# A change to a kernel

A Trainium2 kernel in raw Bass. Each change is traced through the code before it is run; then its result is given, and at the end why.

## The inputs

The reference program's inputs, by name, type and shape:

~~~text
x: float32 [8, 512, 256]
ctx_1024: float32 [8, 512, 256]
mask_1x1xSxS2_bk0: bool [1, 1, 512, 512]
L0_attn_Wq_down: float32 [256, 1024]
L0_attn_Wk_down: float32 [256, 1024]
L0_attn_Wv_down: float32 [256, 1024]
L0_attn_Wq_up_c: float32 [64, 8]
L0_attn_Wq_up_e: float32 [64, 8]
L0_attn_Wk_up_c: float32 [64, 8]
L0_attn_Wk_up_e: float32 [64, 8]
L0_attn_Wv_up: float32 [64, 16]
L0_attn_Wc: float32 [256, 256]
L0_xattn_w_q: float32 [256, 256]
L0_xattn_b_q: float32 [256]
L0_xattn_w_k: float32 [256, 256]
L0_xattn_b_k: float32 [256]
L0_xattn_w_v: float32 [256, 256]
L0_xattn_b_v: float32 [256]
L0_xattn_w_o: float32 [256, 256]
L0_xattn_b_o: float32 [256]
L0_ffn_router_w: float32 [256, 8]
L0_ffn_router_b: float32 [8]
L0_ffn_w1: float32 [8, 256, 1024]
L0_ffn_b1: float32 [8, 1024]
L0_ffn_w2: float32 [8, 1024, 256]
L0_ffn_b2: float32 [8, 256]
~~~

## The kernel

This version passes the check below. Parts that the changes do not touch are left out, as marked.

~~~python
import concourse.bass as bass
from concourse import mybir
from contextlib import ExitStack
F32 = mybir.dt.float32
F32R = mybir.dt.float32r
BF16 = mybir.dt.bfloat16
I32 = mybir.dt.int32
U8 = mybir.dt.uint8
ALU = mybir.AluOpType
ACT = mybir.ActivationFunctionType
AX = mybir.AxisListType
P = 128
B, S, C = 8, 512, 256
H, DH = 16, 16
LAT = 64
TT = S // P
KT = C // P
GROUPS, GH = 4, 4
PAIRS = H // 2
TURNS = 2 * B
NG = TURNS * GROUPS
SPAN = 16 * GROUPS
KEY_ROW = 3
SHIFT_ROW = 63
P1_ROWS = 63
ST_ROWS = 64
VW = DH + 1
VROW = H * VW + 16
BIG = float(2 ** 30)
EPS = 1e-5
E_N, DFF, CAP = 8, 1024, 512
NT = B * TT
NTOK = B * S
ROW = C + E_N
AHEAD = 13
ORDER = {"pv": 0, "st": 1, "p1": 2}
M_KINDS = ("xt", "qk", "v", "mt", "og", "ot", "y", "xt3", "lg", "bo")
def is_cross(t):
    return t >= B
def turned_by_vector(s):
    return s[0] == "qk" and s[1] == 0 and s[3] == 1
def pooled(s):
    return s[0] == "qk" and (not is_cross(s[1]) or s[2] == 0) and not turned_by_vector(s)
def high_first(s):
    return s[0] in ("xt", "ot") or (s[0] == "qk" and is_cross(s[1]) and s[2] == 1) or by_scalar(s)
def by_scalar(s):
    return s[0] == "xt3" or (s[0] in ("qk", "v") and is_cross(s[1]) and (s[0] == "v" or s[2] == 0))
def second_reader(s):
    return high_first(s) and not by_scalar(s)
def program():
    at = {}
    def put(u, *step):
        at.setdefault(u, []).append(step)
# ... lines 54 to 70 left out
        far, near, own, after = (SPAN * (t + i) for i in (-2, -1, 0, 1))
# ... lines 72 to 116 left out
def ordinals(steps, of):
    place = {}
    for s in steps:
        if of(s):
            place[s] = len(place)
    return place
STEPS = program()
M = ordinals(STEPS, lambda s: s[0] in M_KINDS)
BY_M = sorted(M, key=M.get)
HI = ordinals(STEPS, high_first)
FREED = ordinals([s[1:] if s[0] == "rest" else s for s in STEPS if not (s[0] in M_KINDS and second_reader(s))],
                 lambda s: s[0] in M_KINDS and not by_scalar(s))
PO = ordinals(STEPS, pooled)
def attention(nc, x_in, x1, x_out, table, dram, ident, identb, logits):
    ctx = ExitStack()
    with ctx:
        def sb(n, shape, dt):
            return ctx.enter_context(nc.sbuf_tensor(n, shape, dt))
        def sem(n):
            return ctx.enter_context(nc.semaphore(n))
# ... lines 137 to 194 left out
        ps_p1 = ctx.enter_context(nc.psum_tensor("ps_p1", [P, 3, S], F32))
        ps_st = ctx.enter_context(nc.psum_tensor("ps_st", [P, 2, S], F32))
        ps_o = ctx.enter_context(nc.psum_tensor("ps_o", [P, S], F32))
        ps_m = ctx.enter_context(nc.psum_tensor("ps_m", [P, 2, S], F32))
# ... lines 199 to 251 left out
        STACK_DMAS = 12
        MASK_LINKS = 9
        x_v = [a.rearrange("(b t p) c -> b p t c", b=B, p=P) for a in (x_in, x1, x_out, table)]
        key_dram = nc.dram_tensor("key_mask", [1, S], F32).ap()
        def width(g, kt):
            return 0 if is_cross(g // GROUPS) else kt * P
        def keys_of(g, qt):
            return S if is_cross(g // GROUPS) else (qt + 1) * P
        def p1_tile(n):
            return n % 2, n // 2 % TT, n // 8
        def evicted(engine, s):
            if by_scalar(s):
                engine.wait_ge(h_done, HI[s] + 1)
            else:
                engine.wait_ge(m_free, FREED[s] + 1)
        def rope_of(s):
            return rope2 if PO[s] in (1, 3, 5) else rope
        def m_bank(s):
            return ps_m[:, M[s] % 2, :]
        turned = [ps_st[:, 0, :], ps_st[:, 1, :], ps_o[:, :]]
        def head_order(w):
            return w.rearrange("p (r d j) -> p r d j", r=2, d=DH)
        def head_from(bank):
            return bank.rearrange("p (j r d) -> p r d j", r=2, d=DH)
        block = ctx.enter_context(nc.Block())
        @block.sync
        def _(sp):
            def xload(t):
                if t > 0:
                    sp.wait_ge(xn_ready, t)
                if is_cross(t):
                    sp.wait_ge(stored, 16 * (t - B + 1))
                sp.dma_start(xin[:, :, :], x_v[t // B][t % B]).then_inc(x_loaded, 16)
# ... lines 285 to 301 left out
            for s in STEPS:
# ... lines 303 to 373 left out
                elif kind == "key":
# ... lines 375 to 377 left out
                    for r in range(2):
                        row = 64 * r + KEY_ROW
                        sp.dma_start(kst[row:row + 1, buf, :, :].bitcast(F32),
                                     key_dram.unsqueeze(1).to_broadcast([1, PAIRS, S])).then_inc(key_row, 16)
            sp.wait_ge(stored, 16 * TURNS)
            sp.wait_ge(rows_stored, 16 * B)
        @block.gpsimd
        def _(pool):
# ... lines 386 to 394 left out
            def link(ins):
                chain[0] += 1
                ins.then_inc(pool_chain, 1)
                pool.wait_ge(pool_chain, chain[0])
            def deviation(i):
                v, y, a = (lnw[:, i, k, :] for k in range(3))
                link(nc.gpsimd.tensor_scalar(out=v, in0=mv[:, i, :, 1], scalar1=1.0, scalar2=EPS, op0=ALU.mult, op1=ALU.add))
                link(nc.gpsimd.tensor_tensor(out=y, in0=v, in1=half_neg[:, :], op=ALU.pow))
                link(nc.gpsimd.tensor_tensor(out=a, in0=y, in1=y, op=ALU.mult))
                link(nc.gpsimd.tensor_tensor(out=a, in0=a, in1=v, op=ALU.mult))
                link(nc.gpsimd.tensor_scalar(out=a, in0=a, scalar1=-0.5, scalar2=1.5, op0=ALU.mult, op1=ALU.add))
                link(nc.gpsimd.tensor_tensor(out=y, in0=y, in1=a, op=ALU.mult))
            def normalize(x, i, done):
                for t in range(TT):
                    last = nc.gpsimd.tensor_scalar(out=xn[:, t, :], in0=x[:, t, :], scalar1=mv[:, i, t, 0:1],
                                                   scalar2=lnw[:, i, 1, t:t + 1], op0=ALU.subtract, op1=ALU.mult)
                last.then_inc(done, 1)
            def split(hi, lo, src, done):
                link(nc.gpsimd.tensor_scalar(out=hi, in0=src, scalar1=1.0, scalar2=0.0, op0=ALU.mult, op1=ALU.add))
                nc.gpsimd.tensor_tensor(out=lo, in0=src, in1=hi.bitcast(F32), op=ALU.subtract).then_inc(done, 1)
            def run(steps):
                for s in steps:
# ... lines 417 to 441 left out
                    elif kind == "rotate" and pooled(("qk",) + s[1:]):
                        s = ("qk",) + s[1:]
                        t, side, r = s[1:]
                        if is_cross(t):
                            pool.wait_ge(h_done, HI[s] + 1)
                            link(nc.gpsimd.tensor_tensor(out=rope[:, r, :], in0=rope[:, r, :], in1=some_key[:, :], op=ALU.mult))
                        else:
# ... lines 449 to 501 left out
            def fold(i):
                pe.wait_ge(down_loaded[i], 16)
                for half in range(2):
                    for j in range(4):
                        pair = 4 * half + j
                        last = nc.tensor.matmul(ps_p1[32 * j:32 * j + 32, i, half * C:(half + 1) * C], up[:, i, :],
                                                down[i][:, pair * C:(pair + 1) * C], start=True, stop=True)
                last.then_inc(prep_mm, 1)
            def turn_weights(i):
                pe.wait_ge(prep_raw, i + 1)
                for ct in range(KT):
                    for half in range(2):
                        at = ct * C + half * P
                        last = nc.tensor.transpose(turned[i][:, at:at + P], folded[i][:, half * C + ct * P:half * C + ct * P + P], ident[:, :])
                last.then_inc(prep_turned, 1)
            def three(out, w, wsl, x_h, x_l, xsl, x_first):
                n = 0
                for kt in range(KT):
                    for wp, xp in ((0, x_h), (0, x_l), (1, x_h)):
                        a, c = w(wp, kt)[:, wsl], xp[:, kt, xsl]
                        last = nc.tensor.matmul(out, c if x_first else a, a if x_first else c,
                                                start=(n == 0), stop=(n == 3 * KT - 1))
                        n += 1
                return last
            def keep_busy(bank, n):
                for _ in range(n):
                    nc.tensor.matmul(bank, identb[:, :], lower_t[:, 0, :], start=True, stop=True)
# ... lines 529 to 705 left out
        @block.scalar
        def _(act):
            def clear(buf):
                for rows, value, done in ((kst, zero, kst_zero), (qst, unit, qst_ones)):
                    for half in range(2):
                        nc.scalar.activation(rows[:, buf, 4 * half:4 * half + 4, :], value[:, :].unsqueeze(2).to_broadcast([P, 4, S]),
                                             ACT.Copy).then_inc(done, 1)
            def raw(i):
                act.wait_ge(prep_mm, i + 1)
                nc.scalar.activation(folded[i], ps_p1[:, i, :], ACT.Copy).then_inc(prep_raw, 1)
            def high_qk(i):
                act.wait_ge(prep_turned, i + 1)
                for ct in range(KT):
                    last = nc.scalar.activation(head_order(wqk[:, 0, i, ct, :]), head_from(turned[i][:, ct * C:(ct + 1) * C]), ACT.Copy)
                last.then_inc(prep_hi, 1)
            act.wait_ge(zero_made, 2)
            clear(0)
            raw(0)
# ... lines 724 to 729 left out
            def step(s):
                kind = s[0]
                if kind == "st":
                    g, kt, j = s[1:]
                    i, n = 16 * g + 4 * kt + j, S - width(g, kt)
                    act.wait_ge(st_ready, i + 1)
                    nc.scalar.activation(probs[:, kt, j, 0:n], ps_st[:, i % 2, 0:n], ACT.Exp,
                                         scale=float(DH) ** -0.5).then_inc(exp_done, 1)
                elif kind == "pv" and s[2:] == (TT - 1, GH - 1):
                    g = s[1]
                    act.wait_ge(pv_done, g + 1)
                    if g > 0:
                        act.wait_ge(m_ready, M[("og", g - 1)] + 1)
                    nc.scalar.activation(oraw[:, :], ps_o[:, :], ACT.Copy).then_inc(o_raw, 1)
                elif high_first(s):
                    bank = m_bank(s)
                    act.wait_ge(m_ready, M[s] + 1)
                    if kind == "xt":
                        nc.scalar.activation(xt_h[:, s[2], :], bank, ACT.Copy).then_inc(h_done, 1)
                    elif kind == "ot":
                        nc.scalar.activation(ot_h[:, s[2], :], bank, ACT.Copy).then_inc(h_done, 1)
                    elif kind == "xt3":
                        t, k = s[1:]
                        if t > B:
                            act.wait_ge(m_ready, M[("lg", t - 1, 1)] + 1)
                        elif k == 0:
                            act.wait_ge(m_ready, M[("bo",)] + 1)
                            act.wait_ge(w_ready, 3)
                        nc.scalar.activation(xnt[:, k, :], bank, ACT.Copy).then_inc(h_done, 1)
                    elif kind == "v":
                        t = s[1]
                        act.wait_ge(pv_done, GROUPS * (t - 1))
                        for i in range(2):
                            out = vals[:, t % 2, 2 * s[2] + i, 0:H * VW].rearrange("p (h e) -> p h e", e=VW)[:, :, 0:DH]
                            last = nc.scalar.activation(out, bank[:, i * C:(i + 1) * C].rearrange("p (h d) -> p h d", h=H), ACT.Copy)
                        last.then_inc(h_done, 1)
                    elif kind == "qk" and s[2] == 0:
                        t, side, r = s[1:]
                        act.wait_ge(q_pool, PO[s] - 1)
                        nc.scalar.activation(rope[:, r, :], bank, ACT.Identity, bias=bqk[:, side, r:r + 1]).then_inc(h_done, 1)
                    else:
                        t, side, r = s[1:]
                        act.wait_ge(stacked, 16 * STACK_DMAS * t)
                        nc.scalar.activation(qk_h[:, side, r, :], bank, ACT.Identity, bias=bqk[:, side, r:r + 1]).then_inc(h_done, 1)
            for s in STEPS[:first]:
                step(s)
            act.wait_ge(prep_turned, 3)
            nc.scalar.activation(wv[:, 0, :, :], turned[2].rearrange("p (a c) -> p a c", a=KT), ACT.Copy).then_inc(prep_hi, 1)
            act.wait_ge(wc_loaded, 16)
            nc.scalar.activation(wo[:, 0, :, :], wc_raw.rearrange("p (a c) -> p a c", a=KT), ACT.Copy).then_inc(prep_hi, 1)
            clear(1)
            for s in STEPS[first:scores]:
                step(s)
            act.wait_ge(prep_lo, 4)
            act.wait_ge(mask_chain, MASK_LINKS)
            act.wait_ge(key_stored, 16)
            act.wait_ge(small_loaded, 80)
            for k in range(KT):
                last = nc.scalar.activation(bv_wide[:, k, :], half_neg[:, 0:1].to_broadcast([P, P]), ACT.Identity, bias=bv[:, k:k + 1], scale=0.0)
# ... lines 789 to 792 left out
        def _(dve):
            chain = [0]
            def link(ins):
                chain[0] += 1
                ins.then_inc(dve_chain, 1)
                dve.wait_ge(dve_chain, chain[0])
            links = [0]
            def mask_link(ins, waits=True):
                links[0] += 1
                ins.then_inc(mask_chain, 1)
                if waits:
                    dve.wait_ge(mask_chain, links[0])
            def run(steps):
                for s in steps:
                    kind = s[0]
                    if kind in ("ln", "ln3"):
# ... lines 809 to 822 left out
                        for tt in range(TT):
                            last = nc.vector.bn_aggr(mv[:, i, tt, :], stats[:, i, tt, :])
                        last.then_inc(done, 1)
                        if kind == "ln3" and t == TURNS - 1:
                            dve.wait_ge(last_deviation, 1)
# ... lines 828 to 831 left out
                    elif kind == "p1":
# ... lines 833 to 842 left out
                        if is_cross(g // GROUPS):
                            nc.vector.tensor_reduce(mx[:, g % 2, at:at + 1], bank, AX.X, ALU.max).then_inc(max_done, 1)
                        else:
                            nc.vector.tensor_tensor_reduce(out=bank, in0=bank, in1=tri[:, S - keys:S], scale=1.0, scalar=-3.0e38,
                                                           op0=ALU.add, op1=ALU.max,
                                                           accum_out=mx[:, g % 2, at:at + 1]).then_inc(max_done, 1)
                    if kind == "rest":
                        s = s[1:]
# ... lines 851 to 855 left out
                    if high_first(s):
                        dve.wait_ge(h_done, HI[s] + 1)
                    if kind in ("xt", "ot"):
                        hi, lo = (xt_h, xt_l) if kind == "xt" else (ot_h, ot_l)
                        nc.vector.tensor_tensor(out=lo[:, s[2], :], in0=bank, in1=hi[:, s[2], :].bitcast(F32),
                                                op=ALU.subtract).then_inc(m_free, 1)
                    elif kind == "qk":
                        t, side, r = s[1:]
                        if turned_by_vector(s):
# ... lines 865 to 875 left out
                            nc.vector.tensor_tensor(out=qk_l[:, side, r, :], in0=a, in1=qk_h[:, side, r, :].bitcast(F32),
                                                    op=ALU.subtract).then_inc(q_vector, 1)
                            dve.wait_ge(q_vector, side + 1)
                        elif not is_cross(t):
# ... lines 880 to 886 left out
                        else:
                            nc.vector.scalar_tensor_tensor(out=qk_l[:, side, r, :], in0=bank, scalar=bqk[:, side, r:r + 1],
                                                           in1=qk_h[:, side, r, :].bitcast(F32), op0=ALU.add,
                                                           op1=ALU.subtract).then_inc(m_free, 1)
                    elif kind == "v":
                        t = s[1]
# ... lines 893 to 903 left out
                    elif kind == "lg":
                        at = (s[1] - B) * TT + 2 * s[2]
                        nc.vector.tensor_tensor(out=logits[:, at:at + 2, :], in0=bank[:, 0:2 * E_N].rearrange("p (t e) -> p t e", e=E_N),
                                                in1=rb[:, :].unsqueeze(1).to_broadcast([P, 2, E_N]), op=ALU.add).then_inc(m_free, 1)
                    elif kind == "mt":
                        if s[1] > 0:
# ... lines 910 to 933 left out
            def low_qk(i):
                dve.wait_ge(prep_hi, i + 1)
                for ct in range(KT):
                    last = nc.vector.tensor_tensor(out=head_order(wqk[:, 1, i, ct, :]), in0=head_from(turned[i][:, ct * C:(ct + 1) * C]),
                                                   in1=head_order(wqk[:, 0, i, ct, :]).bitcast(F32), op=ALU.subtract)
                last.then_inc(prep_lo, 1)
# ... lines 940 to 963 left out
            nc.vector.tensor_tensor(out=wv[:, 1, :, :], in0=turned[2].rearrange("p (a c) -> p a c", a=KT),
                                    in1=wv[:, 0, :, :].bitcast(F32), op=ALU.subtract).then_inc(prep_lo, 1)
            run(statistics)
            run(STEPS[second:third])
# ... lines 968 to 970 left out
            nc.vector.tensor_tensor(out=wo[:, 1, :, :], in0=wc_raw.rearrange("p (a c) -> p a c", a=KT),
                                    in1=wo[:, 0, :, :].bitcast(F32), op=ALU.subtract).then_inc(prep_lo, 1)
            dve.wait_ge(mask_mm, 3)
            mask_link(nc.vector.tensor_copy(key_mask, ps_o[0:1, :]), False)
            run(STEPS[fourth:])
def mixture(nc, out, table, logits, dram, ident, identb):
    ctx = ExitStack()
    with ctx:
        def sb(n, shape, dt):
            return ctx.enter_context(nc.sbuf_tensor(f"moe_{n}", shape, dt))
        def sem(n):
            return ctx.enter_context(nc.semaphore(f"moe_{n}"))
        FT = DFF // P
        CT = CAP // P
        HI, LO = 32, 16
        HIGH, LOW, HALF = 8, 7, 0.5
# ... lines 987 to 1013 left out
        place_hi = sb("place_hi", [P, E_N, NT], I32)
        place_lo = sb("place_lo", [P, E_N, NT], I32)
        one = sb("one", [P, P], F32)
        before = sb("before", [P, P], BF16)
# ... lines 1018 to 1022 left out
        iota = sb("iota", [P, HI], I32)
        tile_no = sb("tile_no", [P, NT], I32)
        part_no = sb("part_no", [P, 1], F32)
        part_i = sb("part_i", [P, 1], I32)
        hot_hi = sb("hot_hi", [P, 2, NT, HI], BF16)
        hot_lo = sb("hot_lo", [P, 2, NT, LO], BF16)
        hot_id = sb("hot_id", [P, 2, NT, 2, LO], BF16)
# ... lines 1030 to 1035 left out
        w1 = sb("w1", [P, 2, 2, KT, DFF], F32R)
# ... lines 1037 to 1039 left out
        tok = sb("tok", [P, 2, CT, ROW], F32)
        tok_h = sb("tok_h", [P, 2, KT, CAP], F32R)
        tok_l = sb("tok_l", [P, 2, KT, CAP], F32R)
        relu = sb("relu", [P, 2, CAP], F32)
        hid_h = sb("hid_h", [P, 4, CAP], F32R)
        hid_l = sb("hid_l", [P, 4, CAP], F32R)
        part = sb("part", [P, 2, CT, C], F32)
        own = sb("own", [P, 2, CT], F32)
        ps_a = ctx.enter_context(nc.psum_tensor("moe_ps_a", [P, 2, S], F32))
        ps_h = ctx.enter_context(nc.psum_tensor("moe_ps_h", [P, 2, S], F32))
        ps_y = ctx.enter_context(nc.psum_tensor("moe_ps_y", [P, CT, S], F32))
        in_loaded = sem("in_loaded")
        consts = sem("consts")
        pool_chain = sem("pool_chain")
        dve_chain = sem("dve_chain")
        scores_stored = sem("scores_stored")
        scored = sem("scored")
        exp_in = sem("exp_in")
        exp_out = sem("exp_out")
        cnt_ready = sem("cnt_ready")
        cnt_signs = sem("cnt_signs")
        cand_ready = sem("cand_ready")
        same_ready = sem("same_ready")
        cnt_sum = sem("cnt_sum")
        score_turned = sem("score_turned")
        sums_ready = sem("sums_ready")
        begins_ready = sem("begins_ready")
        rank_ready = sem("rank_ready")
        place_turned = sem("place_turned")
        hot_ready = sem("hot_ready")
        id_sum = sem("id_sum")
        id_ready = sem("id_ready")
        id_spread = sem("id_spread")
        ids_ready = sem("ids_ready")
        gathers_begun = sem("gathers_begun")
        first_rows = [sem(f"first_rows_{c}") for c in range(CT)]
        gathered = [sem(f"gathered_{q}") for q in range(2)]
        w_loaded = [sem(f"w_loaded_{q}") for q in range(2)]
        w_high = sem("w_high")
        w_low = sem("w_low")
        t_ready = sem("t_ready")
        own_kept = sem("own_kept")
        t_high = sem("t_high")
        t_free = sem("t_free")
        g_ready = sem("g_ready")
        relu_done = sem("relu_done")
        hid_high = sem("hid_high")
        hid_low = sem("hid_low")
        y_ready = sem("y_ready")
        y_col = sem("y_col")
        weighted = sem("weighted")
        scattered = sem("scattered")
        def hid(buf, e, ft):
            if e == E_N - 1 and ft >= 4:
                term = 0 if buf is hid_h else 1
                return w1[:, (e + 1) % 2, term, (ft - 4) // 2, (ft - 4) % 2 * CAP:((ft - 4) % 2 + 1) * CAP]
            return buf[:, (e * FT + ft) % 4, :]
        block = ctx.enter_context(nc.Block())
        @block.sync
        def _(sp):
            sp.dma_start(b1[:, :, :], dram["b1"]).then_inc(in_loaded, 16)
            sp.dma_start(b2[:, :, :], dram["b2"].partition_broadcast(P)).then_inc(in_loaded, 16)
            def weights(e):
                q = e % 2
                if e >= 2:
                    sp.wait_ge(w_high, 4 * (e - 1))
                    sp.wait_ge(w_low, 4 * (e - 1))
                sp.dma_start(w1r[:, q, :, :], dram["w1"][e].rearrange("(k p) f -> p k f", p=P)).then_inc(w_loaded[q], 16)
                sp.dma_start(w2r[:, q, :, :], dram["w2"][e].rearrange("(k p) f -> p k f", p=P)).then_inc(w_loaded[q], 16)
            weights(0)
# ... lines 1110 to 1113 left out
            for e in range(2, E_N):
                weights(e)
            sp.wait_ge(scattered, 16 * CT * E_N)
        @block.gpsimd
        def _(pool):
# ... lines 1119 to 1136 left out
            def gather(e):
                q = e % 2
                pool.wait_ge(ids_ready, e + 1)
                if e >= 2:
                    pool.wait_ge(t_ready, KT * (e - 1))
                    pool.wait_ge(own_kept, e - 1)
                for c in range(CT):
                    nc.gpsimd.indirect_dma_start(out=tok[:, q, c, :], out_offset=None, in_=table[:, :],
                                                 in_offset=bass.IndirectOffsetOnAxis(ap=ids[:, e, c:c + 1], axis=0)
                                                 ).then_inc(gathered[q] if e > 0 else first_rows[c], 16)
            def scatter(e):
                if e > 0:
                    pool.wait_ge(scattered, 16 * CT * e)
                for c in range(CT):
                    pool.wait_ge(weighted, CT * e + (c + 1))
                    nc.gpsimd.indirect_dma_start(out=out[:, :], out_offset=bass.IndirectOffsetOnAxis(ap=ids[:, e, c:c + 1], axis=0),
                                                 in_=part[:, e % 2, c, :], in_offset=None, compute_op=ALU.add).then_inc(scattered, 16)
# ... lines 1154 to 1162 left out
        def _(pe):
            pe.wait_ge(scored, 1)
            for h in range(2):
                last = nc.tensor.transpose(ps_a[:, 0, h * P:(h + 1) * P], logits[:, h * NT // 2:(h + 1) * NT // 2, :].rearrange("p t e -> p (t e)"), ident[:, :])
            last.then_inc(score_turned, 1)
            pe.wait_ge(same_ready, 1)
            for k in range(HIGH + LOW):
                if k > 0:
                    pe.wait_ge(cand_ready, k + 1)
                nc.tensor.matmul(ps_h[:, 0, 0:1], same[:, :], half_all[:, :], start=True, stop=False)
                pe.wait_ge(cnt_signs, k + 1)
                nc.tensor.matmul(ps_h[:, 0, 0:1], same_half[:, :], cnt_sign[:, :], start=False, stop=True)
                pe.wait_ge(cnt_ready, k + 1)
                nc.tensor.matmul(ps_h[:, 0, 1:3], same[:, :], cnt[:, :], start=True, stop=True).then_inc(cnt_sum, 1)
            pe.wait_ge(sums_ready, 1)
            nc.tensor.matmul(ps_h[:, 1, 0:4], same_before[:, :], sums[:, :, :].rearrange("p k h -> p (k h)"), start=True, stop=False)
            for k in range(2):
                nc.tensor.matmul(ps_h[:, 1, 2 * k + 1:2 * k + 2], same[:, :], sums[:, k, 0:1], start=False, stop=(k == 1))
            for h in range(2):
                last = nc.tensor.matmul(ps_h[:, 0, 0:1], same[:, :], sums[:, 0, h:h + 1], start=(h == 0), stop=(h == 1))
            last.then_inc(begins_ready, 1)
            pe.wait_ge(rank_ready, 1)
            for h in range(2):
                last = nc.tensor.transpose(ps_a[:, 1, h * P:(h + 1) * P], rank[:, h, :], ident[:, :])
            last.then_inc(place_turned, 1)
            pe.wait_ge(consts, 1)
            def list_ids(e):
                q = e % 2
                pe.wait_ge(hot_ready, e + 1)
                if e > 0:
                    pe.wait_ge(ids_ready, e)
                if e >= 2:
                    pe.wait_ge(t_free, KT * (e - 1))
                for t in range(NT):
                    last = nc.tensor.matmul(ps_a[0:HI, 0, 0:2 * LO], hot_hi[:, q, t, :], hot_id[:, q, t, :, :].rearrange("p a b -> p (a b)"),
                                            start=(t == 0), stop=(t == NT - 1))
                last.then_inc(id_sum, 1)
            def spread_ids(e):
                pe.wait_ge(id_ready, e + 1)
                nc.tensor.matmul(ps_a[:, 0, 64:64 + LO], spread[:, :], id_tok[:, e % 2, :], start=True, stop=True).then_inc(id_spread, 1)
            def turn_first_tokens():
                pe.wait_ge(ids_ready, 2)
                for c in range(CT):
                    pe.wait_ge(first_rows[c], 16)
                    for k in range(KT):
                        last = nc.tensor.transpose(ps_a[:, k, c * P:(c + 1) * P], tok[:, 0, c, k * P:(k + 1) * P], ident[:, :])
                        if c == CT - 1:
                            last.then_inc(t_ready, 1)
            def turn_tokens(e, k):
                q = e % 2
                pe.wait_ge(gathered[q], 16 * CT * (e // 2 + q))
                if k == 0:
                    pe.wait_ge(ids_ready, min(e + 2, E_N))
                pe.wait_ge(t_free, KT * (e - 1) + k + 1)
                for c in range(CT):
                    last = nc.tensor.transpose(ps_a[:, k, c * P:(c + 1) * P], tok[:, q, c, k * P:(k + 1) * P], ident[:, :])
                last.then_inc(t_ready, 1)
            def hidden(e, ft):
                q, i = e % 2, e * FT + ft
                if i >= 2:
                    pe.wait_ge(relu_done, i - 1)
                    pe.wait_ge(hid_high, i - 1)
                n = 0
                for k in range(KT):
                    if ft == 0:
                        pe.wait_ge(t_free, KT * e + k + 1)
                    for wp, xp in ((0, tok_h), (0, tok_l), (1, tok_h)):
                        last = nc.tensor.matmul(ps_h[:, i % 2, :], w1[:, q, wp, k, ft * P:(ft + 1) * P], xp[:, q, k, :],
                                                start=(n == 0), stop=(n == 3 * KT - 1))
                        n += 1
                last.then_inc(g_ready, 1)
            def result(e, ft):
                q, i = e % 2, e * FT + ft
                pe.wait_ge(hid_low, i + 1)
                if ft == 0 and e > 0:
                    pe.wait_ge(weighted, CT * e)
                for c in range(CT):
                    at = slice(c * P, (c + 1) * P)
                    for n, (xp, wp) in enumerate(((hid_h, 0), (hid_h, 1), (hid_l, 0))):
                        last = nc.tensor.matmul(ps_y[:, c, 0:C], hid(xp, e, ft)[:, at], w2[:, q, wp, ft, :],
                                                start=(ft == 0 and n == 0), stop=(ft == FT - 1 and n == 2))
                last.then_inc(y_ready, 1)
            def last_results():
                e = E_N - 1
                q = e % 2
                pe.wait_ge(weighted, CT * e)
                for c in range(CT):
                    at = slice(c * P, (c + 1) * P)
                    for ft in range(FT):
                        if c == 0:
                            pe.wait_ge(hid_low, e * FT + ft + 1)
                        for n, (xp, wp) in enumerate(((hid_h, 0), (hid_h, 1), (hid_l, 0))):
                            last = nc.tensor.matmul(ps_y[:, c, 0:C], hid(xp, e, ft)[:, at], w2[:, q, wp, ft, :],
                                                    start=(ft == 0 and n == 0), stop=(ft == FT - 1 and n == 2))
                    last.then_inc(y_col, 1)
            def keep_busy(n):
                for _ in range(n):
                    nc.tensor.matmul(ps_y[:, CT - 1, :], same[:, :], above[:, :, :].rearrange("p h k -> p (h k)").bitcast(BF16),
                                     start=True, stop=True)
            list_ids(0)
            spread_ids(0)
            keep_busy(9)
            list_ids(1)
            spread_ids(1)
            turn_first_tokens()
            keep_busy(2)
            for e in range(E_N - 1):
                pe.wait_ge(w_low, 4 * e + 2)
                for ft in range(FT):
                    hidden(e, ft)
                    if ft == 2:
                        pe.wait_ge(w_low, 4 * e + 4)
                    if ft >= 2:
                        result(e, ft - 2)
                    if e + 2 < E_N and ft == 2:
                        list_ids(e + 2)
                    if e + 2 < E_N and ft == 4:
                        spread_ids(e + 2)
                    if e + 1 < E_N and ft >= FT - KT:
                        turn_tokens(e + 1, ft - (FT - KT))
                result(e, FT - 2)
                result(e, FT - 1)
            pe.wait_ge(w_low, 4 * E_N)
            for ft in range(FT):
                hidden(E_N - 1, ft)
            last_results()
        @block.scalar
        def _(act):
            act.wait_ge(exp_in, 1)
            nc.scalar.activation(logits[:, :, :], logits[:, :, :], ACT.Exp).then_inc(exp_out, 1)
            for k in range(HIGH + LOW):
                act.wait_ge(cand_ready, k + 1)
                with nc.allow_low_precision("sums of 256 signs are even and exact"):
                    nc.scalar.activation(sign[:, :, :], high[:, :, :] if k < HIGH else score[:, :, :], ACT.Sign, bias=cand[:, 1:2], scale=-1.0,
                                         accum_out=cnt_sign[:, :]).then_inc(cnt_signs, 1)
            def high_w(e, part):
                q = e % 2
                if part == 0:
                    act.wait_ge(w_loaded[q], 32 * (e // 2 + 1))
                    if e >= 2:
                        act.wait_ge(y_ready, FT * (e - 1))
                if part < 2:
                    nc.scalar.activation(w1[:, q, 0, part, :], w1r[:, q, part, :], ACT.Copy).then_inc(w_high, 1)
                else:
                    at = slice((part - 2) * FT // 2, (part - 1) * FT // 2)
                    nc.scalar.activation(w2[:, q, 0, at, :], w2r[:, q, at, :], ACT.Copy).then_inc(w_high, 1)
            def high_tokens(e, k):
                act.wait_ge(t_ready, KT * e + (k + 1))
                nc.scalar.activation(tok_h[:, e % 2, k, :], ps_a[:, k, :], ACT.Copy).then_inc(t_high, 1)
            for part in range(4):
                high_w(0, part)
            act.wait_ge(in_loaded, 32)
            for k in range(KT):
                high_tokens(0, k)
            for e in range(E_N):
                for ft in range(FT):
                    i = e * FT + ft
                    act.wait_ge(g_ready, i + 1)
                    if i >= 2:
                        act.wait_ge(hid_low, i - 1)
                    nc.scalar.activation(relu[:, i % 2, :], ps_h[:, i % 2, :], ACT.Relu, bias=b1[:, e, ft:ft + 1]).then_inc(relu_done, 1)
                    if i >= 4:
                        act.wait_ge(y_ready, min(i - 3, (E_N - 1) * FT))
                    nc.scalar.activation(hid(hid_h, e, ft), ps_h[:, i % 2, :], ACT.Relu, bias=b1[:, e, ft:ft + 1]).then_inc(hid_high, 1)
                    if e + 1 < E_N and 1 <= ft <= 4:
                        high_w(e + 1, ft - 1)
                    if e + 1 < E_N and ft >= FT - KT:
                        high_tokens(e + 1, ft - (FT - KT))
        @block.vector
        def _(dve):
            n = [0]
            def link(ins):
                n[0] += 1
                ins.then_inc(dve_chain, 1)
                dve.wait_ge(dve_chain, n[0])
            link(nc.vector.tensor_reduce(top[:, :], logits[:, :, :], AX.X, ALU.max))
            nc.vector.tensor_tensor(out=logits[:, :, :], in0=logits[:, :, :], in1=top[:, :].unsqueeze(2).to_broadcast([P, NT, E_N]),
                                    op=ALU.subtract).then_inc(exp_in, 1)
            with nc.allow_low_precision("zeros and ones"):
                link(nc.vector.tensor_reduce(own_row[:, :], identb[:, :].rearrange("p (t e) -> p e t", e=E_N), AX.X, ALU.max))
            link(nc.vector.tensor_copy(same[:, :].rearrange("p (t e) -> p t e", e=E_N), own_row[:, :].unsqueeze(1).to_broadcast([P, P // E_N, E_N])))
            nc.vector.memset(half_all[:, :], float(NT * P // 2 // (P // E_N)))
            nc.vector.tensor_scalar(out=same_half[:, :], in0=same[:, :], scalar1=-HALF, scalar2=None, op0=ALU.mult).then_inc(same_ready, 1)
# ... lines 1346 to 1425 left out
            def places(some):
                link(nc.vector.tensor_scalar(out=place[:, some, :], in0=ps_a[:, 1, 0:2 * P].rearrange("p (t e) -> p e t", e=E_N)[:, some, :],
                                             scalar1=-1.0, scalar2=None, op0=ALU.add))
                link(nc.vector.tensor_scalar(out=place_hi[:, some, :], in0=place[:, some, :], scalar1=4, scalar2=None, op0=ALU.arith_shift_right))
                link(nc.vector.tensor_scalar(out=place_lo[:, some, :], in0=place[:, some, :], scalar1=LO - 1, scalar2=None, op0=ALU.bitwise_and))
            places(slice(0, 1))
            def one_hots(e):
                q = e % 2
                if e >= 2:
                    dve.wait_ge(id_sum, e - 1)
                hi, lo = (v[:, e, :].unsqueeze(2) for v in (place_hi, place_lo))
                nc.vector.tensor_tensor(out=hot_hi[:, q, :, :], in0=hi.to_broadcast([P, NT, HI]),
                                        in1=iota[:, :].unsqueeze(1).to_broadcast([P, NT, HI]), op=ALU.is_equal)
                link(nc.vector.tensor_tensor(out=hot_lo[:, q, :, :], in0=lo.to_broadcast([P, NT, LO]),
                                             in1=iota[:, 0:LO].unsqueeze(1).to_broadcast([P, NT, LO]), op=ALU.is_equal))
                nc.vector.tensor_tensor(out=hot_id[:, q, :, 0, :], in0=hot_lo[:, q, :, :],
                                        in1=tile_no[:, :].unsqueeze(2).to_broadcast([P, NT, LO]), op=ALU.mult)
                nc.vector.tensor_scalar(out=hot_id[:, q, :, 1, :], in0=hot_lo[:, q, :, :], scalar1=part_no[:, 0:1], scalar2=None,
                                        op0=ALU.mult).then_inc(hot_ready, 1)
            def take_ids(e):
                q = e % 2
                dve.wait_ge(id_sum, e + 1)
                link(nc.vector.tensor_copy(id_part[:, q, :], ps_a[0:HI, 0, LO:2 * LO]))
                nc.vector.scalar_tensor_tensor(out=id_tok[:, q, :], in0=ps_a[0:HI, 0, 0:LO], scalar=float(P), in1=id_part[:, q, :],
                                               op0=ALU.mult, op1=ALU.add).then_inc(id_ready, 1)
            def column_ids(e):
                q = e % 2
                dve.wait_ge(id_spread, e + 1)
                link(nc.vector.tensor_tensor(out=id_wide[:, q, :].rearrange("p (j c) -> p j c", j=4),
                                             in0=ps_a[:, 0, 64:64 + LO].rearrange("p (j c) -> p j c", j=4),
                                             in1=quarter[:, :].unsqueeze(2).to_broadcast([P, 4, 4]), op=ALU.mult))
                with nc.allow_low_precision("one of four is not zero"):
                    nc.vector.tensor_reduce(ids[:, e, :], id_wide[:, q, :].rearrange("p (j c) -> p c j", j=4), AX.X,
                                            ALU.add).then_inc(ids_ready, 1)
            def low_w(e, part):
                q = e % 2
                dve.wait_ge(w_high, 4 * e + part + 1)
                if part < 2:
                    out_, raw, hi = w1[:, q, 1, part, :], w1r[:, q, part, :], w1[:, q, 0, part, :]
                else:
                    at = slice((part - 2) * FT // 2, (part - 1) * FT // 2)
                    out_, raw, hi = w2[:, q, 1, at, :], w2r[:, q, at, :], w2[:, q, 0, at, :]
                nc.vector.tensor_tensor(out=out_, in0=raw, in1=hi.bitcast(F32), op=ALU.subtract).then_inc(w_low, 1)
            def low_tokens(e, k):
                dve.wait_ge(t_high, KT * e + (k + 1))
                if k == 0:
                    nc.vector.tensor_copy(own[:, e % 2, :], tok[:, e % 2, :, C + e]).then_inc(own_kept, 1)
                nc.vector.tensor_tensor(out=tok_l[:, e % 2, k, :], in0=ps_a[:, k, :], in1=tok_h[:, e % 2, k, :].bitcast(F32),
                                        op=ALU.subtract).then_inc(t_free, 1)
            def weigh_bias(e, c):
                if c == 0:
                    dve.wait_ge(own_kept, e + 1)
                    if e >= 2:
                        dve.wait_ge(scattered, 16 * CT * (e - 1))
                last = nc.vector.tensor_scalar(out=part[:, e % 2, c, :], in0=b2[:, e, :], scalar1=own[:, e % 2, c:c + 1],
                                               scalar2=None, op0=ALU.mult)
                if c == CT - 1:
                    link(last)
            dve.wait_ge(in_loaded, 32)
            one_hots(0)
            take_ids(0)
            column_ids(0)
            places(slice(1, E_N))
            one_hots(1)
            take_ids(1)
            column_ids(1)
            dve.wait_ge(gathers_begun, 1)
            for half in range(2):
                low_w(0, half)
            for k in range(KT):
                low_tokens(0, k)
            for half in range(2, 4):
                low_w(0, half)
            for e in range(E_N):
                for ft in range(FT):
                    i = e * FT + ft
                    dve.wait_ge(relu_done, i + 1)
                    dve.wait_ge(hid_high, i + 1)
                    nc.vector.tensor_tensor(out=hid(hid_l, e, ft), in0=relu[:, i % 2, :], in1=hid(hid_h, e, ft).bitcast(F32),
                                            op=ALU.subtract).then_inc(hid_low, 1)
                    if e == 0 and ft == 0:
                        one_hots(2)
                    if ft == 2:
                        weigh_bias(e, 0)
                        weigh_bias(e, 1)
                    if ft == 5:
                        weigh_bias(e, 2)
                        weigh_bias(e, 3)
                    if e + 3 < E_N and ft == 5:
                        one_hots(e + 3)
                    if e + 2 < E_N and ft == 3:
                        take_ids(e + 2)
# ... lines 1518 to 1532 left out
    def arr(k):
        return np.asarray(inputs[k])
    def stack_order(w):
        v = w.reshape(w.shape[:-1] + (PAIRS, 2, DH))
        n = v.ndim
        return v.transpose(tuple(range(n - 3)) + (n - 2, n - 1, n - 3)).reshape(w.shape)
# ... lines 1539 to 1562 left out
def decoder_layer(nc, dram, out):
    with ExitStack() as ctx:
        ident = ctx.enter_context(nc.sbuf_tensor("ident", [P, P], F32))
        identb = ctx.enter_context(nc.sbuf_tensor("identb", [P, P], BF16))
        logits = ctx.enter_context(nc.sbuf_tensor("logits", [P, NT, E_N], F32))
        made = ctx.enter_context(nc.semaphore("ident_made"))
        with nc.Block() as block:
            @block.gpsimd
            def _(pool):
                nc.gpsimd.memset(ident[:, :], 0.0).then_inc(made, 1)
                nc.gpsimd.memset(identb[:, :], 0.0).then_inc(made, 1)
                pool.wait_ge(made, 2)
                for t in (ident, identb):
                    nc.gpsimd.affine_select(out=t[:, :], in_=t[:, :], compare_op=ALU.not_equal, fill=1.0, base=0,
                                            pattern=[[-1, P]], channel_multiplier=1).then_inc(made, 1)
                pool.wait_ge(made, 4)
        x1 = nc.dram_tensor("x_after_self", [NTOK, C], F32).ap()
        table = nc.dram_tensor("rows_with_scores", [NTOK, ROW], F32).ap()
        attention(nc, dram["x"], x1, out, table, dram, ident, identb, logits)
        mixture(nc, out, table, logits, dram, ident, identb)
def kernel(**inputs):
# ... lines 1584 to 1588 left out
    for name, a in layout(inputs).items():
        arrays[f"in_{name}_dram"] = a
        dram[name] = nc.dram_tensor(f"in_{name}_dram", a.shape, mybir.dt.from_np(a.dtype), kind="ExternalInput").ap()
    out = nc.dram_tensor("out_dram", [NTOK, C], F32, kind="ExternalOutput").ap()
# ... lines 1593 to 1596 left out
~~~

## The check

Each version is built for the chip and then run in the instruction-level simulator with its race detector on. The run must end, and the outputs must be finite and agree with the reference within bounds. A version can fail by a data race, a semaphore race, a deadlock, NaN or inf, wrong values, a read of memory that it has not written, or a refusal by the build. The simulator fills memory that was never written with NaN and refuses most reads of bytes that still belong to an earlier tile. The race detector takes semaphore waits and drains, with what follows from them, as order. Queue order serves between TensorE's matmuls and transposes, except in the row-tile case below; on another engine it does not order a compute instruction's write after an earlier compute instruction's read, whatever the distance. It also counts as data races, when nothing orders them, two engines on one PSUM bank and 32-partition quadrant, reads included; two matmuls from different row tiles of one tiling mode into one bank and quadrant; and two Pool instructions in which different Q7 cores both read or both write the same 16 partitions, the cores being counted from each operand's start partition. A wait on an engine's compute instruction covers its earlier compute instructions. Most reads of SBUF or PSUM bytes last written under another tensor's name are refused, padding included.

## Change 1, to the kernel above

~~~diff
--- before.py
+++ after.py
@@ -1067,6 +1067,9 @@
         rank_ready = sem("rank_ready")
         place_turned = sem("place_turned")
         hot_ready = sem("hot_ready")
+        lo_first = sem("lo_first")
+        part_first = sem("part_first")
+        hot_half = sem("hot_half")
         id_sum = sem("id_sum")
         id_ready = sem("id_ready")
         id_spread = sem("id_spread")
@@ -1078,6 +1081,9 @@
         w_high = sem("w_high")
         w_low = sem("w_low")
         t_ready = sem("t_ready")
+        turned_half = sem("turned_half")
+        high_half = sem("high_half")
+        low_half = sem("low_half")
         own_kept = sem("own_kept")
         t_high = sem("t_high")
         t_free = sem("t_free")
@@ -1188,12 +1194,18 @@
             pe.wait_ge(consts, 1)
             def list_ids(e):
                 q = e % 2
-                pe.wait_ge(hot_ready, e + 1)
+                if e == 0:
+                    pe.wait_ge(part_first, 1)
+                    pe.wait_ge(hot_half, 1)
+                else:
+                    pe.wait_ge(hot_ready, e + 1)
                 if e > 0:
                     pe.wait_ge(ids_ready, e)
                 if e >= 2:
                     pe.wait_ge(t_free, KT * (e - 1))
                 for t in range(NT):
+                    if e == 0 and t == NT // 2:
+                        pe.wait_ge(hot_ready, 1)
                     last = nc.tensor.matmul(ps_a[0:HI, 0, 0:2 * LO], hot_hi[:, q, t, :], hot_id[:, q, t, :, :].rearrange("p a b -> p (a b)"),
                                             start=(t == 0), stop=(t == NT - 1))
                 last.then_inc(id_sum, 1)
@@ -1206,6 +1218,8 @@
                     pe.wait_ge(first_rows[c], 16)
                     for k in range(KT):
                         last = nc.tensor.transpose(ps_a[:, k, c * P:(c + 1) * P], tok[:, 0, c, k * P:(k + 1) * P], ident[:, :])
+                        if c == CT // 2 - 1:
+                            last.then_inc(turned_half, 1)
                         if c == CT - 1:
                             last.then_inc(t_ready, 1)
             def turn_tokens(e, k):
@@ -1231,6 +1245,30 @@
                                                 start=(n == 0), stop=(n == 3 * KT - 1))
                         n += 1
                 last.then_inc(g_ready, 1)
+            def first_hidden():
+                for half in range(2):
+                    at = slice(half * CAP // 2, (half + 1) * CAP // 2)
+                    for ft in range(2):
+                        n = 0
+                        for wp, xp in ((0, tok_h), (1, tok_h), (0, tok_l)):
+                            for k in range(KT):
+                                if half == 0 and ft == 0:
+                                    if xp is tok_l:
+                                        pe.wait_ge(low_half, k + 1)
+                                    else:
+                                        pe.wait_ge(high_half, k + 1)
+                                    if wp == 1:
+                                        pe.wait_ge(w_low, k + 1)
+                                if half == 1 and ft == 0:
+                                    if xp is tok_l:
+                                        pe.wait_ge(t_free, k + 1)
+                                    else:
+                                        pe.wait_ge(t_high, k + 1)
+                                last = nc.tensor.matmul(ps_h[:, ft, at], w1[:, 0, wp, k, ft * P:(ft + 1) * P], xp[:, 0, k, at],
+                                                        start=(n == 0), stop=(n == 3 * KT - 1))
+                                n += 1
+                        if half == 1:
+                            last.then_inc(g_ready, 1)
             def result(e, ft):
                 q, i = e % 2, e * FT + ft
                 pe.wait_ge(hid_low, i + 1)
@@ -1266,10 +1304,14 @@
             spread_ids(1)
             turn_first_tokens()
             keep_busy(2)
+            pe.wait_ge(w_high, 2)
+            first_hidden()
             for e in range(E_N - 1):
-                pe.wait_ge(w_low, 4 * e + 2)
+                if e > 0:
+                    pe.wait_ge(w_low, 4 * e + 2)
                 for ft in range(FT):
-                    hidden(e, ft)
+                    if e > 0 or ft >= 2:
+                        hidden(e, ft)
                     if ft == 2:
                         pe.wait_ge(w_low, 4 * e + 4)
                     if ft >= 2:
@@ -1312,8 +1354,14 @@
             for part in range(4):
                 high_w(0, part)
             act.wait_ge(in_loaded, 32)
+            act.wait_ge(lo_first, 1)
+            nc.scalar.activation(hot_id[:, 0, :, 1, :], hot_lo[:, 0, :, :], ACT.Copy, scale=part_no[:, 0:1]).then_inc(part_first, 1)
             for k in range(KT):
-                high_tokens(0, k)
+                act.wait_ge(turned_half, k + 1)
+                nc.scalar.activation(tok_h[:, 0, k, 0:CAP // 2], ps_a[:, k, 0:CAP // 2], ACT.Copy).then_inc(high_half, 1)
+            for k in range(KT):
+                act.wait_ge(t_ready, k + 1)
+                nc.scalar.activation(tok_h[:, 0, k, CAP // 2:CAP], ps_a[:, k, CAP // 2:CAP], ACT.Copy).then_inc(t_high, 1)
             for e in range(E_N):
                 for ft in range(FT):
                     i = e * FT + ft
@@ -1442,6 +1490,17 @@
                                         in1=tile_no[:, :].unsqueeze(2).to_broadcast([P, NT, LO]), op=ALU.mult)
                 nc.vector.tensor_scalar(out=hot_id[:, q, :, 1, :], in0=hot_lo[:, q, :, :], scalar1=part_no[:, 0:1], scalar2=None,
                                         op0=ALU.mult).then_inc(hot_ready, 1)
+            def first_one_hots():
+                hi, lo = (v[:, 0, :].unsqueeze(2) for v in (place_hi, place_lo))
+                nc.vector.tensor_tensor(out=hot_lo[:, 0, :, :], in0=lo.to_broadcast([P, NT, LO]),
+                                        in1=iota[:, 0:LO].unsqueeze(1).to_broadcast([P, NT, LO]), op=ALU.is_equal).then_inc(lo_first, 1)
+                dve.wait_ge(lo_first, 1)
+                nc.vector.tensor_tensor(out=hot_id[:, 0, :, 0, :], in0=hot_lo[:, 0, :, :],
+                                        in1=tile_no[:, :].unsqueeze(2).to_broadcast([P, NT, LO]), op=ALU.mult)
+                for half, done in enumerate((hot_half, hot_ready)):
+                    at = slice(half * NT // 2, (half + 1) * NT // 2)
+                    nc.vector.tensor_tensor(out=hot_hi[:, 0, at, :], in0=hi[:, at, :].to_broadcast([P, NT // 2, HI]),
+                                            in1=iota[:, :].unsqueeze(1).to_broadcast([P, NT // 2, HI]), op=ALU.is_equal).then_inc(done, 1)
             def take_ids(e):
                 q = e % 2
                 dve.wait_ge(id_sum, e + 1)
@@ -1482,7 +1541,7 @@
                 if c == CT - 1:
                     link(last)
             dve.wait_ge(in_loaded, 32)
-            one_hots(0)
+            first_one_hots()
             take_ids(0)
             column_ids(0)
             places(slice(1, E_N))
@@ -1493,7 +1552,14 @@
             for half in range(2):
                 low_w(0, half)
             for k in range(KT):
-                low_tokens(0, k)
+                dve.wait_ge(high_half, k + 1)
+                nc.vector.tensor_tensor(out=tok_l[:, 0, k, 0:CAP // 2], in0=ps_a[:, k, 0:CAP // 2], in1=tok_h[:, 0, k, 0:CAP // 2].bitcast(F32),
+                                        op=ALU.subtract).then_inc(low_half, 1)
+            for k in range(KT):
+                dve.wait_ge(t_high, k + 1)
+                nc.vector.tensor_tensor(out=tok_l[:, 0, k, CAP // 2:CAP], in0=ps_a[:, k, CAP // 2:CAP], in1=tok_h[:, 0, k, CAP // 2:CAP].bitcast(F32),
+                                        op=ALU.subtract).then_inc(t_free, 1)
+            nc.vector.tensor_copy(own[:, 0, :], tok[:, 0, :, C]).then_inc(own_kept, 1)
             for half in range(2, 4):
                 low_w(0, half)
             for e in range(E_N):
~~~

### Trace

1. The hunks in order.
 - New semaphores: `lo_first`, `part_first`, `hot_half`, `turned_half`, `high_half`, `low_half`.
 - `list_ids(0)`: waits on `part_first` and `hot_half`, and on `hot_ready` only at t = NT // 2 = 16.
 - `turn_first_tokens`: the transposes at c = 1 also increment `turned_half`. Buffer `ps_a`, banks 0 and 1.
 - `first_hidden`: matmuls into `ps_h` banks 0 and 1 in column halves of 256, from `w1`, `tok_h`, `tok_l`.
 - Main loop: waits on `w_high` 2, calls `first_hidden`, and skips `hidden(0, 0)` and `hidden(0, 1)`.
 - ScalarE: writes `hot_id[:, 0, :, 1, :]`, then takes `tok_h` from `ps_a` in halves, with `high_half` and `t_high`.
 - VectorE: `first_one_hots` replaces `one_hots(0)`; `tok_l` in halves with `low_half` and `t_free`; the `own` copy moves after them.

2. `first_one_hots`. NT = 8 * 4 = 32.
 - VectorE writes `hot_lo[:, 0]`, increments `lo_first` to 1 and waits for it. It then writes `hot_id[:, 0, :, 0, :]`, then `hot_hi` tiles 0..15 (`hot_half`) and tiles 16..31 (`hot_ready` to 1).
 - ScalarE waits `lo_first` 1, reads `hot_lo`, writes `hot_id[:, 0, :, 1, :]` and increments `part_first`. The bytes differ from those VectorE writes at that time.
 - TensorE waits `part_first` 1 and `hot_half` 1 before t = 0. The wait on `hot_half` covers the earlier VectorE writes of `hot_lo` and of half 0 of `hot_id`. At t = 16 it waits `hot_ready` 1.
 - All three inputs are covered. `one_hots(1)` takes `hot_ready` to 2, and `list_ids(1)` waits for 2, so the counts still match.

3. Does the later `one_hots(2)` overwrite `hot_lo[:, 0]` or `hot_id[:, 0]` while ScalarE still uses them? It runs `dve.wait_ge(id_sum, e - 1)`, that is 1. `id_sum` 1 comes from a TensorE matmul issued after the wait on `part_first`, so the ScalarE access has ended. That question closes. The ScalarE operand `scale=part_no[:, 0:1]` is a [P, 1] pointer, which the engine takes. The writer of `part_no` is in left-out lines, so its order before `lo_first` cannot be read here.

4. Can the new waits stall?
 - ScalarE reaches the wait on `lo_first` after `high_w(0, 0..3)` and `in_loaded` 32. Those need only weight loads and `in_loaded`, not ids. VectorE's `first_one_hots` needs only `in_loaded` and earlier work.
 - TensorE then gives `id_sum`; VectorE `take_ids(0)` gives `id_ready`; the ids for experts 0 and 1 follow.
 - VectorE runs `low_w(0, 0..1)` on `w_high` 1 and 2, before its token halves. `first_hidden` waits `w_low` 1 and 2, which are produced before the `low_half` it waits on next. No cycle appears.

5. `turn_first_tokens`. The loop is c = 0..3 outside and k = 0..1 inside:
 - c = 0 writes columns 0..127 of bank 0, then of bank 1.
 - c = 1 writes columns 128..255 of each, incrementing `turned_half` to 1 (bank 0) and 2 (bank 1).
 - c = 2 waits only `first_rows[2]` 16, then writes columns 256..383 of bank 0 and of bank 1.
 - c = 3 waits `first_rows[3]` 16, writes columns 384..511, and increments `t_ready` to 1 and 2.

 `ps_a` is [P, 2, S] in F32, so each index k is 512 * 4 = 2048 bytes, exactly one bank.

6. ScalarE against those transposes. The read is `act.wait_ge(turned_half, k + 1)` followed by an activation from `ps_a[:, k, 0:CAP // 2]`, columns 0..255 of bank k. What orders it against the c = 2 transposes into columns 256..383 of the same bank?
 - From TensorE to ScalarE: `turned_half` 1 covers transposes up to (c = 1, k = 0), not c = 2.
 - From ScalarE to TensorE: the next TensorE wait is `first_rows[2]`, raised by a gather DMA. The printed `gather` for e = 0 waits `ids_ready` 1 and nothing of `high_half`. TensorE first waits on `high_half` in `first_hidden`, after all eight transposes and `keep_busy(2)`.

 So the ScalarE read of bank 0 and the TensorE write of bank 0 are unordered, on all four quadrants, since both span 128 partitions. Disjoint columns do not help: the Trainium skill's PSUM page states that two engines on one bank and quadrant collide whichever bytes they touch. This is a suspicion that stands.

7. Could arrival times save it, with all gathers done, or ScalarE being late? The check takes semaphore waits and drains as order, and there is neither between these two. In the version before the change, ScalarE read the bank only after `t_ready`, which followed the last transpose into it. That wait no longer precedes the first-half read.

8. VectorE against ScalarE on the same banks.
 - VectorE, after `high_half` 1, reads `ps_a[:, 0, 0:256]`.
 - ScalarE, after `t_ready` 1, reads `ps_a[:, 0, 256:512]`. Its wait names TensorE only, and VectorE's `low_half` is not awaited by ScalarE.

 Both read bank 0 on the same quadrants with no order; two reads count as well. The first-half VectorE reads can also overlap the c = 2 and c = 3 transposes, since TensorE does not wait for `low_half` before them. These are second and third instances of the same fault.

9. `first_hidden`, for the remaining places.
 - Half 0, ft 0, bank 0: n = 0 has `start=True` into columns 0..255; n = 5 stops. The same follows for ft 1 in bank 1. Half 1 starts again in bank 0 on columns 256..511, which clears the written bits of the whole bank but not the data. The half-0 groups had already finished, so their sums stay.
 - `g_ready` rises to 1 and 2 in half 1 only, ft 0 then ft 1. Could ScalarE read bank 0 on `g_ready` 1 while TensorE writes? After that TensorE writes bank 1 (ft 1), then `hidden(0, 2)` in bank 0 after `relu_done` 1 and `hid_high` 1. That closes.
 - Inputs: `high_half` 1, 2, `w_low` 1, 2 and `low_half` 1, 2 precede the half-0 operands; `t_high` and `t_free` precede those of half 1. ft 1 inherits these waits from ft 0 on the same queue.

10. `own` and `t_free`. `tok[:, 0, :, C]` is column C + 0, right for expert 0. The copy follows VectorE's wait on `t_high` 2, hence `t_ready` 2 and all `first_rows`. `gather(2)` still waits `own_kept` 1 and `t_ready` 2. `turn_tokens(1, k)` waits `t_free` k + 1, after which ScalarE and VectorE have finished bank k. These counts agree.

11. Weighing. The values, the semaphore counts and the SBUF orders hold up in the printed lines. The fault met first is the one in step 6: ScalarE reading half of bank k of `ps_a` while TensorE transposes c = 2 and c = 3 into the other half of that bank with no wait between them. The missing order exists on every schedule, and step 8 adds unordered ScalarE and VectorE reads. The forecast is a data race through a PSUM bank conflict.

Verdict before the run: it fails with a data race (chance of passing: 4 in 100).

### Result

The version failed with a data race.

~~~text
PsumBankConflict: PSUM bank conflict (core 0): Activation READ(moe_ps_a) and the earlier PE WRITE(moe_ps_a) both use PSUM bank 0, partitions 0-31, and nothing orders them: the earlier instruction is PE instruction #5131 and engine Activation is only synchronized with PE instructions through #5127.
Prior Instruction I-23683 :  PE Matmult wait:S[moe_first_rows_3]>=16 out=[dt.float32@moe_ps_a_set+384:[[1024, 128], [1, 128]]] in=[dt.float32@ident_set:[[128, 128], [1, 128]], dt.float32@moe_tok_set+792:[[2112, 128], [1, 128]]] start_tensor_calc=True stop_tensor_calc=True is_transpose=True tile_size=(128, 128) tile_position=(0, 0)  update:S[moe_t_ready]++1
Current Instruction I-25445 : ACT Activation wait:S[moe_turned_half]>=1 out=[dt.float32r@moe_tok_h_set:[[2048, 128], [1, 256]]] in=[dt.float32@moe_ps_a_set:[[1024, 128], [1, 256]], 0, 1, 0] func=ActivationFunctionType.Copy  update:S[moe_high_half]++1
~~~

## Trying a fix

Step 6 found it. PE #5131, I-23683, is the `c = 3`, `k = 0` transpose (`ps_a` offset 384); Activation I-25445 is ordered only through #5127, `turned_half` 1. A repair needs one bank per token half; step 8's reader pairs need whole-half waits.

~~~diff
--- before.py
+++ after.py
@@ -1218,5 +1218,6 @@
                     pe.wait_ge(first_rows[c], 16)
                     for k in range(KT):
-                        last = nc.tensor.transpose(ps_a[:, k, c * P:(c + 1) * P], tok[:, 0, c, k * P:(k + 1) * P], ident[:, :])
+                        at = k * CAP // 2 + c % 2 * P
+                        last = nc.tensor.transpose(ps_a[:, c // 2, at:at + P], tok[:, 0, c, k * P:(k + 1) * P], ident[:, :])
                         if c == CT // 2 - 1:
                             last.then_inc(turned_half, 1)
@@ -1358,9 +1359,9 @@
             nc.scalar.activation(hot_id[:, 0, :, 1, :], hot_lo[:, 0, :, :], ACT.Copy, scale=part_no[:, 0:1]).then_inc(part_first, 1)
             for k in range(KT):
-                act.wait_ge(turned_half, k + 1)
-                nc.scalar.activation(tok_h[:, 0, k, 0:CAP // 2], ps_a[:, k, 0:CAP // 2], ACT.Copy).then_inc(high_half, 1)
+                act.wait_ge(turned_half, KT)
+                nc.scalar.activation(tok_h[:, 0, k, 0:CAP // 2], ps_a[:, 0, k * CAP // 2:(k + 1) * CAP // 2], ACT.Copy).then_inc(high_half, 1)
             for k in range(KT):
-                act.wait_ge(t_ready, k + 1)
-                nc.scalar.activation(tok_h[:, 0, k, CAP // 2:CAP], ps_a[:, k, CAP // 2:CAP], ACT.Copy).then_inc(t_high, 1)
+                act.wait_ge(t_ready, KT)
+                nc.scalar.activation(tok_h[:, 0, k, CAP // 2:CAP], ps_a[:, 1, k * CAP // 2:(k + 1) * CAP // 2], ACT.Copy).then_inc(t_high, 1)
             for e in range(E_N):
                 for ft in range(FT):
@@ -1553,10 +1554,10 @@
                 low_w(0, half)
             for k in range(KT):
-                dve.wait_ge(high_half, k + 1)
-                nc.vector.tensor_tensor(out=tok_l[:, 0, k, 0:CAP // 2], in0=ps_a[:, k, 0:CAP // 2], in1=tok_h[:, 0, k, 0:CAP // 2].bitcast(F32),
+                dve.wait_ge(high_half, KT)
+                nc.vector.tensor_tensor(out=tok_l[:, 0, k, 0:CAP // 2], in0=ps_a[:, 0, k * CAP // 2:(k + 1) * CAP // 2], in1=tok_h[:, 0, k, 0:CAP // 2].bitcast(F32),
                                         op=ALU.subtract).then_inc(low_half, 1)
             for k in range(KT):
-                dve.wait_ge(t_high, k + 1)
-                nc.vector.tensor_tensor(out=tok_l[:, 0, k, CAP // 2:CAP], in0=ps_a[:, k, CAP // 2:CAP], in1=tok_h[:, 0, k, CAP // 2:CAP].bitcast(F32),
+                dve.wait_ge(t_high, KT)
+                nc.vector.tensor_tensor(out=tok_l[:, 0, k, CAP // 2:CAP], in0=ps_a[:, 1, k * CAP // 2:(k + 1) * CAP // 2], in1=tok_h[:, 0, k, CAP // 2:CAP].bitcast(F32),
                                         op=ALU.subtract).then_inc(t_free, 1)
             nc.vector.tensor_copy(own[:, 0, :], tok[:, 0, :, C]).then_inc(own_kept, 1)
~~~

Bank 0 now holds chunks 0 and 1, bank 1 chunks 2 and 3. Each bank passes whole from TensorE to ScalarE to VectorE, by counts of `KT` = 2. `turn_tokens(1, k)` waits `t_free` `k + 1`: 1 follows every read of these chunks in bank 0, 2 every read of them in bank 1. The waits form no cycle and the values keep their columns. A second fault behind the first, likely in left-out lines, is the remaining risk. Chance of passing: 88 in 100.

The patched version passed the check.

The run confirms that the two-bank layout with `KT` waits passes; it was not run on a chip. The patch cures the fault and keeps the half-wise start. It gives up a smaller overlap: both k of a half are transposed before ScalarE starts, and converted before VectorE starts. "A repair needs one bank per token half" and "need whole-half waits" are too strong: a TensorE wait on `high_half` before `c = 2` could also order step 6's pair, and ScalarE waits on `low_half` before its second-half reads could order step 8's reader pairs.

## Why change 1 failed

The rule that decides is the check's, in line with the Trainium skill's PSUM page: two engines are kept apart by bank and 32-partition quadrant, not by column, and two reads count too. Before the change ScalarE read bank k once, whole, after its last transpose, and VectorE read it after `t_high` k + 1, when that one ScalarE read had ended.

The same page says such an overlap on trn2 raises `PSUM_COLLISION` and that the colliding reader mostly gets wrong data. A run on a chip would therefore be expected to raise that error whenever the two coincide (not run).

The trace in hindsight. The forecast was right, and step 6 decided it. The message names the c = 3 transpose; step 6 names c = 2, and step 11 names both.

Step 3 left the writer of `part_no` open because those lines are left out; the patched version keeps that read and passes, which settles the doubt for the simulator. Step 4's finding of no cycle rests partly on left-out lines, since VectorE also waits on `gathers_begun`.

The second fault, step 8's ScalarE and VectorE reads of one bank, was not reported. The patched version lacks it: VectorE reads bank 0 after `high_half` 2, when ScalarE's next reads of `ps_a` are in bank 1, and it reads bank 1 after `t_high` 2.

To carry over. When a PSUM tile's hand-over is split into halves so that a reader starts earlier, check that the halves lie in different banks or different 32-partition quadrants, or that waits order the writer and the reader, and that waits order any two readers on different engines that share a bank and quadrant; disjoint columns of one bank and quadrant do not separate two engines.
